# Rebalancing the attention phase of the cross-attention and MoE kernel: one-hot rows moved from GpSimd to VectorE, with GpSimd and ScalarE work re-ordered

A Trainium2 kernel in raw Bass, reviewed for correctness before it was run.

## The reference

~~~python
import numpy as np
import jax
import jax.numpy as jnp
def _softmax(x, axis=-1):
    return jax.nn.softmax(x, axis=axis)
def _gelu(x):
    return jax.nn.gelu(x, approximate=True)
def _silu(x):
    return jax.nn.silu(x)
def _sigmoid(x):
    return jax.nn.sigmoid(x)
def _layernorm(x, axis=-1, eps=1e-05):
    m = jnp.mean(x, axis=axis, keepdims=True)
    v = jnp.var(x, axis=axis, keepdims=True)
    return (x - m) / jnp.sqrt(v + eps)
def _scatter_add(tgt, idx, src, axis=0):
    return tgt.at[idx].add(src)
def _segment_sum(src, seg, n):
    return jax.ops.segment_sum(src, seg, n)
kernel_name = 'mk_xattn_ffn_d1_seqx_r4_4ec89c'
def setup_inputs(seed: int=0):
    np.random.seed(seed)
    _w = jnp.asarray
    def _rec_inputs():
        import jax
        import jax.numpy as jnp
        _rk = jax.random.key(seed)
        x = 7.22e-05 + 1 * jax.random.normal(jax.random.fold_in(_rk, 1), (16, 128, 256), jnp.float32)
        _lenS = 128 - jax.random.randint(jax.random.fold_in(_rk, 7), (16,), 0, max(1, 128 // 4) + 1, jnp.int32)
        _lenS2 = 128 - jax.random.randint(jax.random.fold_in(_rk, 8), (16,), 0, max(1, 128 // 4) + 1, jnp.int32)
        _ctx_1024P = jax.random.normal(jax.random.fold_in(_rk, 11), (16, 16, 256), jnp.float32)
        _ctx_1024c = jax.random.dirichlet(jax.random.fold_in(_rk, 511), 0.3 * jnp.ones((16,), jnp.float32), (16, 128))
        _ctx_1024t = jnp.einsum('bsk,bkd->bsd', _ctx_1024c, _ctx_1024P)
        _ctx_1024t = _ctx_1024t * jax.lax.rsqrt(jnp.mean(jnp.square(_ctx_1024t)) + 1e-12) * 0.953939
        ctx_1024 = 0.00191187 + 0.999416 * (_ctx_1024t + 0.3 * jax.random.normal(jax.random.fold_in(_rk, 611), (16, 128, 256), jnp.float32))
        return (x, ctx_1024)
    x, ctx_1024 = _rec_inputs()
    def _L0_xattn_setup():
        import jax, jax.numpy as jnp
        import numpy as np
        EPS = 1e-06
        def _rmsnorm(x, w, eps=EPS):
            x32 = x.astype(jnp.float32)
            var = jnp.mean(x32 * x32, axis=-1, keepdims=True)
            return (x32 * jax.lax.rsqrt(var + eps)).astype(x.dtype) * w
        key = jax.random.key(seed)
        ks = jax.random.split(key, 6)
        B, S, K, H = (4, 512, 64, 256)
        return {'hidden_states': jax.random.normal(ks[0], (B, S, H), jnp.float32), 'memory_state': jax.random.normal(ks[1], (B, K, H), jnp.float32), 'q_w': jax.random.normal(ks[2], (H, H), jnp.float32) * (1.0 / np.sqrt(H)), 'k_w': jax.random.normal(ks[3], (H, H), jnp.float32) * (1.0 / np.sqrt(H)), 'norm_w': jnp.ones((H,), jnp.float32), 'gate_w': jax.random.normal(ks[4], (H, H), jnp.float32) * 0.02, 'gate_b': jnp.zeros((H,), jnp.float32)}
    _L0_xattn_all = _L0_xattn_setup()
    _L0_xattn_in = {k: v for k, v in _L0_xattn_all.items() if k in ('q_w', 'k_w', 'norm_w', 'gate_w', 'gate_b')}
    del _L0_xattn_all
    def _L0_ffn_setup():
        import jax, jax.numpy as jnp
        import numpy as np
        S, B, D, E, C, FF = (512, 4, 256, 8, 512, 1024)
        N = S * B
        key = jax.random.key(seed)
        ks = jax.random.split(key, 7)
        return {'hidden_states': jax.random.normal(ks[0], (S, B, D), dtype=jnp.float32), 'combine_weights': jax.random.uniform(ks[1], (N, E), dtype=jnp.float32), 'top_idx': jax.random.randint(ks[2], (C, E), 0, N, dtype=jnp.int64), 'W1': jax.random.normal(ks[3], (E, D, FF), dtype=jnp.float32) * (1.0 / np.sqrt(D)), 'b1': jnp.zeros((E, FF), dtype=jnp.float32), 'W2': jax.random.normal(ks[4], (E, FF, D), dtype=jnp.float32) * (1.0 / np.sqrt(FF)), 'b2': jnp.zeros((E, D), dtype=jnp.float32)}
    _L0_ffn_all = _L0_ffn_setup()
    _L0_ffn_in = {k: v for k, v in _L0_ffn_all.items() if k in ('combine_weights', 'top_idx', 'W1', 'b1', 'W2', 'b2')}
    del _L0_ffn_all
    return {'x': x, 'ctx_1024': ctx_1024, 'L0_xattn_q_w': _L0_xattn_in['q_w'], 'L0_xattn_k_w': _L0_xattn_in['k_w'], 'L0_xattn_norm_w': _L0_xattn_in['norm_w'], 'L0_xattn_gate_w': _L0_xattn_in['gate_w'], 'L0_xattn_gate_b': _L0_xattn_in['gate_b'], 'L0_ffn_combine_weights': _L0_ffn_in['combine_weights'], 'L0_ffn_top_idx': _L0_ffn_in['top_idx'], 'L0_ffn_W1': _L0_ffn_in['W1'], 'L0_ffn_b1': _L0_ffn_in['b1'], 'L0_ffn_W2': _L0_ffn_in['W2'], 'L0_ffn_b2': _L0_ffn_in['b2']}
def reference(x, ctx_1024, L0_xattn_q_w, L0_xattn_k_w, L0_xattn_norm_w, L0_xattn_gate_w, L0_xattn_gate_b, L0_ffn_combine_weights, L0_ffn_top_idx, L0_ffn_W1, L0_ffn_b1, L0_ffn_W2, L0_ffn_b2):
    import jax
    import jax.numpy as jnp
    def _L0_xattn_ref(hidden_states, memory_state, q_w, k_w, norm_w, gate_w, gate_b):
        import jax, jax.numpy as jnp
        import numpy as np
        EPS = 1e-06
        def _rmsnorm(x, w, eps=EPS):
            x32 = x.astype(jnp.float32)
            var = jnp.mean(x32 * x32, axis=-1, keepdims=True)
            return (x32 * jax.lax.rsqrt(var + eps)).astype(x.dtype) * w
        B, S, H = hidden_states.shape
        K = memory_state.shape[1]
        scale = 1.0 / np.sqrt(H)
        normed = _rmsnorm(hidden_states, norm_w)
        v_pool = jnp.concatenate([normed, memory_state], axis=1)
        q = jnp.einsum('bsh,oh->bso', normed, q_w)
        k = jnp.einsum('bth,oh->bto', v_pool, k_w)
        logits = jnp.einsum('bsd,btd->bst', q, k) * scale
        local = jnp.tril(jnp.ones((S, S), bool))
        mask = jnp.concatenate([local, jnp.ones((S, K), bool)], axis=1)
        logits = jnp.where(mask[None], logits, -jnp.inf)
        attn = jax.nn.softmax(logits, axis=-1)
        h_tilde = jnp.einsum('bst,bth->bsh', attn, v_pool)
        alpha = jax.nn.sigmoid(jnp.einsum('bsh,oh->bso', hidden_states, gate_w) + gate_b)
        return (1.0 - alpha) * hidden_states + alpha * h_tilde
    def _L0_ffn_ref(hidden_states, combine_weights, top_idx, W1, b1, W2, b2):
        import jax, jax.numpy as jnp
        import numpy as np
        S, B, D, E, C, FF = (512, 4, 256, 8, 512, 1024)
        N = S * B
        s, b, d = hidden_states.shape
        x = hidden_states.reshape(-1, d)
        tok = top_idx.T
        gathered = x[tok]
        h = jax.nn.gelu(jnp.einsum('ecd,edf->ecf', gathered, W1) + b1[:, None, :])
        out_e = jnp.einsum('ecf,efd->ecd', h, W2) + b2[:, None, :]
        e_ids = jnp.arange(tok.shape[0])[:, None]
        w = combine_weights[tok, e_ids]
        weighted = (out_e * w[..., None]).reshape(-1, d)
        out = jnp.zeros_like(x).at[tok.reshape(-1)].add(weighted)
        return out.reshape(s, b, d)
    x = x + _L0_xattn_ref(_layernorm(x, axis=-1), ctx_1024, L0_xattn_q_w, L0_xattn_k_w, L0_xattn_norm_w, L0_xattn_gate_w, L0_xattn_gate_b)
    x = x + _L0_ffn_ref(_layernorm(x, axis=-1), L0_ffn_combine_weights, L0_ffn_top_idx, L0_ffn_W1, L0_ffn_b1, L0_ffn_W2, L0_ffn_b2)
    return x
_drawn_inputs = setup_inputs
def setup_inputs(seed=0):
    import zlib
    import numpy as np
    out = dict(_drawn_inputs(seed))
    spreads = {'L0_xattn_norm_w': (1.0, 0.6),
     'L0_xattn_gate_b': (0.0, 0.47),
     'L0_ffn_b1': (0.0, 0.1),
     'L0_ffn_b2': (0.0, 0.1)}
    factors = {}
    for name, (base, spread) in spreads.items():
        noise = np.random.default_rng([zlib.crc32(name.encode()), seed]).standard_normal(out[name].shape)
        drawn = base * np.exp(spread * noise) if base else spread * noise
        out[name] = jnp.asarray(drawn.astype(out[name].dtype))
    for name, factor in factors.items():
        out[name] = (out[name] * factor).astype(out[name].dtype)
    return out
~~~

## The kernel before

This version passed the check below.

Parts that the change does not touch are left out, as marked.

~~~python
import concourse.bass as bass
from concourse import mybir
from contextlib import ExitStack
def build_xattn_moe(nc, x_in, ctx_in, q_w, k_w, norm_w, gate_w, gate_b, comb_w, top_idx, W1, b1, W2, b2, out):
    F32, F32R, BF16, I32, U32 = (mybir.dt.float32, mybir.dt.float32r, mybir.dt.bfloat16,
                                 mybir.dt.int32, mybir.dt.uint32)
    ALU, ACT = mybir.AluOpType, mybir.ActivationFunctionType
    ds = bass.ds
    P = 128
    NB, S, H = x_in.shape
    N = NB * S
    KH = H // P
    NPAIR = NB // 2
    SCALE = float(H) ** -0.5
    C, NE = top_idx.shape
    FF = W1.shape[2]
    NF = FF // P
    NT = C // P
    ROW = H + NE
    LN_EPS, RMS_EPS = 1e-5, 1e-6
    PIECE = 512
    W1C = KH * FF
    WC = W1C + NF * H
    X_GROUPS = ((0, 2), (2, 4), (4, 6), (6, 10), (10, NB))
    IDX_PARTS = 8
    NCH = 4
    CH = WC // NCH
    DUP = 1024.0
    SKIP = 4096.0
    MASKED = -1e30
    LAST = 7
    NG = 4
    EARLY_PAIRS = NPAIR - 3
    EARLY = 2 * EARLY_PAIRS
    assert NPAIR == LAST + 1 and NE == LAST + 1
    ctx = ExitStack()
    with ctx:
        def sb(name, shape, dt=F32):
            return ctx.enter_context(nc.sbuf_tensor(name, shape, dt))
        def sem(name):
            return ctx.enter_context(nc.semaphore(name))
        rows_dram = nc.dram_tensor("token_rows", [N, ROW], F32, kind="Internal").ap()
# ... lines 43 to 126 left out
        banks = [ctx.enter_context(nc.psum_tensor(f"bank{i}", [P, 512], F32)) for i in range(8)]
# ... lines 128 to 237 left out
        def each_item(eng, body):
            body(0, 0, 0)
            with eng.Fori(0, 3) as i:
                body(2 * i + 1, 1, i)
                body(2 * i + 2, 0, i + 1)
            body(LAST, 1, 3)
        def each_pair(eng, body):
            body(0, 0, 0)
            with eng.Fori(0, 2) as i:
                body(2 * i + 1, 1, i)
                body(2 * i + 2, 0, i + 1)
            body(LAST - 2, 1, 2)
            body(LAST - 1, 0, 3)
            body(LAST, 1, 3)
        def has_second_next(pair):
            return not isinstance(pair, int) or pair + 2 < NPAIR
        def has_third_next(pair):
            return not isinstance(pair, int) or pair + 3 < NPAIR
        def steps_before(e):
            return NF * e
# ... lines 258 to 263 left out
        def next_rows_at(e):
            return 5 if is_first(e) else 4
        def is_first(item):
            return isinstance(item, int) and item == 0
        def is_last(item):
            return isinstance(item, int) and item == LAST
        def w_chunk(e, c):
            if c < KH:
                return W1[ds(e, 1), c * P:(c + 1) * P, :].rearrange("e p f -> p (e f)")
            t = NF // (NCH - KH)
            return W2[ds(e, 1), (c - KH) * t * P:(c - KH + 1) * t * P, :].rearrange("e (f p) d -> p (e f) d", p=P)
        def w_chunk_dst(c):
            dst = w_raw[:, c * CH:(c + 1) * CH]
            return dst if c < KH else dst.rearrange("p (f d) -> p f d", d=H)
        @block.sync
        def _(sp):
# ... lines 280 to 315 left out
            for r in range(NPAIR):
                sp.wait_ge(x2_rdy, r + 1)
                sp.dma_start(out_v[:, 2 * r:2 * r + 2, :], x2[:, r % 2, :, :]).then_inc(x2_out[r % 2], 16)
                if r + 3 < NPAIR:
                    sp.wait_ge(pv_mm, r + 2)
                    load_ctx(r + 3)
                if r == LAST:
                    for b in range(2):
                        sp.wait_ge(last_xn[b], 1)
# ... lines 325 to 328 left out
                if r + 3 < IDX_PARTS:
                    load_lists(r + 2)
                if r == LAST - 1:
                    for t in range(NT):
                        sp.wait_ge(first_rows_in[t], 16)
                    for late in (LAST - 2, LAST - 1):
                        sp.wait_ge(xn_rdy, 2 * late + 2)
                        sp.dma_start(rows_v[:, 2 * late:2 * late + 2, 0:H], xn2[:, late % 2, :, :])\
                            .then_inc(xn_out[late % 2], 16)
                    sp.wait_ge(onehot_rdy, NB - EARLY)
                    load_lists(IDX_PARTS - 1)
                if r == NPAIR // 2 - 1:
                    sp.wait_ge(ident_rdy, 2)
                    zeros = causal[:, S:2 * S].rearrange("p (b c) -> p b c", b=1).broadcast_to([P, NB - EARLY, S])
                    for j in range(KH):
                        sp.dma_start(rows_v[:, EARLY:NB, j * S:(j + 1) * S], zeros).then_inc(zeros_in, 16)
                if r % 2 == 1:
                    sp.wait_ge(wlo0_rdy, r + 1)
# ... lines 347 to 354 left out
        def _(pool):
            g = nc.gpsimd
            g.memset(junk[:, :], 0.0).then_inc(warm_rdy, 1)
            g.memset(ident[:, :], 0.0).then_inc(consts, 1)
            g.memset(ones_row[:, :], 1.0).then_inc(ones_rdy, 1)
            g.memset(half_neg[:, :, :], -0.5).then_inc(consts, 1)
            g.memset(causal[:, :], 0.0).then_inc(consts, 1)
            pool.wait_ge(consts, 3)
            g.affine_select(out=ident[:, :], in_=ident[:, :], compare_op=ALU.not_equal, fill=1.0, base=0,
                            pattern=[[-1, P]], channel_multiplier=1).then_inc(ident_rdy, 1)
            g.affine_select(out=causal[:, 0:S], in_=causal[:, 0:S], compare_op=ALU.is_ge, fill=-MASKED, base=0,
                            pattern=[[-1, S]], channel_multiplier=1).then_inc(ident_rdy, 1)
            g.iota(tok_i[:, :], pattern=[[S, NB - EARLY]], base=EARLY * S, channel_multiplier=1).then_inc(tok_rdy, 1)
            def x_powers(b0, b1_, n):
                pool.wait_ge(st_x, n)
                g.tensor_tensor(pow_out[:, :, b0:b1_], pow_in[:, :, b0:b1_], half_neg[:, :, b0:b1_], ALU.pow)\
                    .then_inc(pow_rdy, 1)
            def hn_shifts(b0, b1_, powers):
                pool.wait_ge(pow_rdy, powers)
                g.tensor_tensor(hn_shift[:, b0:b1_], neg_mean[:, b0:b1_], pow_out[:, 1, b0:b1_], ALU.mult)\
                    .then_inc(hs_rdy, 1)
            def normed_rows(p, s):
                pool.wait_ge(hn_rdy, 2 * p + 2)
                g.tensor_tensor(normed[:, s, :, :], hn[:, s, :, :],
                                norm_w_bc.rearrange("p (b h) -> p b h", b=1).broadcast_to([P, 2, H]), ALU.mult)\
                    .then_inc(n_rdy, 1)
            idx = bass.IndirectOffsetOnAxis
            x_powers(0, 2, 1)
            x_powers(2, 4, 2)
            hn_shifts(2, 4, 2)
            x_powers(4, 6, 3)
            hn_shifts(4, 6, 3)
            pool.wait_ge(bc_rdy, 1)
            normed_rows(0, 0)
            x_powers(6, 10, 4)
            hn_shifts(6, 10, 4)
            def rstd(r, s):
                pool.wait_ge(ve_rdy, r + 1)
                g.tensor_tensor(rstd2[:, s, :], var_eps[:, s, :], half_neg[:, 0, 0:2], ALU.pow).then_inc(rstd_rdy, 1)
            def one_hot(b):
                g.tensor_scalar(onehot[:, b - EARLY, :], list0_f, tok_f[:, b - EARLY:b - EARLY + 1], None, ALU.is_equal).then_inc(onehot_rdy, 1)
            def gather_first_rows(tiles):
                pool.wait_ge(comb_in, 16)
                pool.wait_ge(idx_in, 16)
                pool.wait_ge(zeros_in, 16 * KH)
                for s in range(2):
                    pool.wait_ge(xn_out[s], 16 + 16 * ((EARLY_PAIRS + 1 - s) // 2))
                for t in tiles:
                    g.indirect_dma_start(xg[:, 0, t, :], None, rows_dram, list_of(0, t)).then_inc(first_rows_in[t], 16)
            def expert0_lo(p):
                pool.wait_ge(whi_rdy, p + 1)
                col = ds(p * PIECE, PIECE)
                g.tensor_tensor(w_lo[:, 0, col], w_raw[:, col], w_hi[:, 0, col].bitcast(F32), ALU.subtract)\
                    .then_inc(wlo0_rdy, 1)
            def attention(p, s):
                pool.wait_ge(h_rdy, 2 * p + 2)
                g.tensor_tensor(x_plus_h[:, s, :], x_all[:, ds(p * (2 * H), 2 * H)],
                                h[:, s, :, :].rearrange("p b h -> p (b h)"), ALU.add).then_inc(xh_rdy, 1)
                if not is_last(p):
                    if not is_first(p):
                        pool.wait_ge(pv_mm, p)
                        take_waits(pool)
                    normed_rows(p + 1, 1 - s)
                if not is_first(p) and not is_last(p):
                    pool.wait_ge(x2_rdy, p)
                    if p == 1:
                        pool.wait_ge(tok_rdy, 2)
                        pool.wait_ge(list0_rdy, 1)
                    one_hot(EARLY + p - 1)
                if p >= LAST - 1:
                    gather_first_rows(range(0, NT // 2) if p == LAST - 1 else range(NT // 2, NT))
                if is_first(p):
                    x_powers(10, NB, 5)
                    hn_shifts(10, NB, 5)
                else:
                    rstd(p - 1, 1 - s)
                if p < LAST - 1:
                    expert0_lo(p)
            def list_of(e, t):
                return idx(idx_all[:, t, e:e + 1].bitcast(U32), 0)
            for p in range(NPAIR):
                attention(p, p % 2)
            def last_rstd(b):
                pool.wait_ge(ve_rdy, NPAIR + b)
                g.tensor_tensor(rstd2[:, 1, b:b + 1], var_eps[:, 1, b:b + 1], half_neg[:, 0, 0:1], ALU.pow)\
                    .then_inc(rstd_rdy, 1)
            for b in range(2):
                last_rstd(b)
            flat = out.rearrange("b s h -> (b s) h")
            def gather_rows(e, s):
                for t in range(NT):
                    g.indirect_dma_start(xg[:, s, t, :], None, rows_dram, list_of(e, t)).then_inc(xg_in[s], 16)
            def gather_sums(e):
                for t in range(NT):
                    g.indirect_dma_start(accg[:, t, :], None, flat, list_of(e, t)).then_inc(acc_in[t], 16)
            def scatter_sums(e):
                for t in range(NT):
                    pool.wait_ge(acc_in[t], 16 * e + 16)
                    take_waits(pool)
                for t in range(NT):
                    pool.wait_ge(new_rdy, NT * e + t + 1)
                    take_waits(pool)
                    g.indirect_dma_start(flat, idx(sidx[:, t:t + 1].bitcast(U32), 0), newrow[:, t, :], None,
                                         bounds_check=N - 1, oob_is_err=False).then_inc(scat, 16)
            for s in range(2):
                pool.wait_ge(xn_out[s], 16 * (NPAIR // 2) + 16 + 16 * s)
                pool.wait_ge(x2_out[s], 16 * (NPAIR // 2) + 16)
            gather_rows(1, 1)
            pool.wait_ge(pv_mm, NPAIR)
            g.memset(seen, 1.0).then_inc(consts, 1)
            pool.wait_ge(consts, 4)
            for t in range(NT):
                g.affine_select(out=seen[:, t, :], in_=seen[:, t, :], compare_op=ALU.is_ge, fill=DUP, base=-t,
                                pattern=[[1, C]], channel_multiplier=-NT).then_inc(seen_rdy, 1)
# ... lines 469 to 478 left out
            for e in range(NE):
                expert(e, e % 2)
            scatter_sums(LAST)
            pool.wait_ge(scat, 16 * NT * NE)
        @block.scalar
        def _(act):
# ... lines 485 to 499 left out
            def query(p):
                act.wait_ge(q_mm, p + 1)
                a.activation(qT[:, :, :], ps_q, ACT.Copy, scale=-SCALE).then_inc(q_ev, 1)
            def context_transposed(p, s):
                act.wait_ge(cT_mm, p + 1)
                a.copy(keysT[:, s, :, :, S:2 * S].rearrange("p b k t -> p k b t"), ps_cT).then_inc(cT_ev, 1)
# ... lines 506 to 511 left out
            def normalised_x2(r, s, use):
                act.wait_ge(xn_out[s], 16 * use + 16)
                act.wait_ge(shift_rdy, r + 1)
                for b in range(2):
                    a.activation(xn2[:, s, b, :], x2[:, s, b, :], ACT.Identity, bias=shift2[:, s, b:b + 1],
                                 scale=rstd2[:, s, b:b + 1]).then_inc(xn_rdy, 1)
            def hn_rows(p, s):
                if not (isinstance(p, int) and p == 1):
                    act.wait_ge(n_rdy, p - 1)
                act.wait_ge(hn_rdy, 2 * p)
                act.wait_ge(hs_rdy, p if isinstance(p, int) else 4)
                for b in range(2):
                    a.activation(hn[:, s, b, :], x_all[:, ds((2 * p + b) * H, H)], ACT.Identity,
                                 bias=hn_shift[:, ds(2 * p + b, 1)], scale=pow_out[:, 1, ds(2 * p + b, 1)])\
                        .then_inc(hn_rdy, 1)
            def expert0_hi(p):
                col = ds(p * PIECE, PIECE)
                a.copy(w_hi[:, 0, col], w_raw[:, col]).then_inc(whi_rdy, 1)
            def attention(p, s, use):
                if is_last(p):
                    act.wait_ge(xn_rdy, 2 * p - 2)
                    act.wait_ge(q_mm, NPAIR)
                    a.copy(late_hi[0], xn2[:, s, :, :]).then_inc(late_hi_rdy, 1)
                for b in range(2):
                    act.wait_ge(log_rdy, 2 * p + b + 1)
                    a.activation(probs[:, b, :], probs[:, b, :], ACT.Exp, bias=neg_mx[:, b:b + 1], scale=-1.0,
                                 accum_out=rsum[:, b:b + 1]).then_inc(exp_rdy, 1)
                if is_first(p):
                    hn_transposed(1, 1)
                    hn_rows(2, 0)
                elif has_second_next(p):
                    hn_transposed(p + 2, s)
                act.wait_ge(pT_mm, p + 1)
                a.copy(probsT, ps_pT).then_inc(pT_ev, 1)
                if is_first(p):
                    act.wait_ge(hnT_lo_rdy, 2)
                    normed_transposed(1, 1)
                elif has_second_next(p):
                    normed_transposed(p + 2, s)
                act.wait_ge(gate_rdy, 2 * p + 2)
                a.activation(gate_t, gate_t, ACT.Tanh, scale=0.5).then_inc(tanh_rdy, 1)
                if not is_last(p):
                    query(p + 1)
                    context_transposed(p + 1, 1 - s)
                if is_first(p):
                    hn_transposed(2, 0)
                    normed_transposed(2, 0)
                    for c in range(NCH):
                        act.wait_ge(w_in[c], 16)
                expert0_hi(p)
                if is_last(p):
                    act.wait_ge(setup_mm, 4)
                    a.copy(biasT[:, :], banks[0][:, 0:NE * NF]).then_inc(setup_ev, 1)
                    a.activation(table_junk[:, :], junk[:, 0:2], ACT.Gelu_apprx_tanh)
                if has_third_next(p):
                    hn_rows(p + 3, 1 - s)
                if not is_first(p):
                    normalised_x2(p - 1, 1 - s, use if s == 1 else use - 1)
                if is_first(p):
                    act.wait_ge(list0_mm, 1)
                    a.copy(list0_f, ps_list[:, :]).then_inc(list0_rdy, 1)
                if is_last(p):
                    act.wait_ge(xn_rdy, 2 * p)
                    a.copy(late_hi[1], xn2[:, 1 - s, :, :]).then_inc(late_hi_rdy, 1)
            M_high(0)
            hn_transposed(0, 0)
            M_high(1)
            act.wait_ge(hnT_lo_rdy, 1)
            normed_transposed(0, 0)
            act.wait_ge(bc_mm, 1)
            a.copy(vec_bc[:, :], banks[7][:, :]).then_inc(bc_rdy, 1)
            query(0)
            context_transposed(0, 0)
            hn_rows(1, 1)
            act.wait_ge(setup_mm, 3)
            a.copy(gateT_hi[:, :, :], ps_gate).then_inc(setup_ev, 1)
            each_pair(act, attention)
            act.wait_ge(shift_rdy, NPAIR)
            a.activation(xn_last[:, 0, :], x2[:, 1, 0, :], ACT.Identity, bias=shift2[:, 1, 0:1], scale=rstd2[:, 1, 0:1])\
                .then_inc(last_xn[0], 1)
            for b in range(2):
                act.wait_ge(shift_rdy, NPAIR + b)
                a.activation(late_hi[2][:, b, :], x2[:, 1, b, :], ACT.Identity, bias=shift2[:, 1, b:b + 1],
                             scale=rstd2[:, 1, b:b + 1]).then_inc(late_hi_rdy, 1)
# ... lines 596 to 600 left out
            def expert(e, s, use):
                for f in range(NF):
                    bias = biasT[:, ds(e * NF + f, 1)]
                    if is_last(e) and f == NF - 1:
                        for part in range(2):
                            c = half_slots(part)
                            if part == 0:
                                act.wait_ge(last_up_half, 1)
                            else:
                                act.wait_ge(up_mm, steps_until(e))
                            a.activation(g32[:, f % NG, c], ps_up_last[part][:, c], ACT.Gelu_apprx_tanh, bias=bias)
                            a.activation(g_hi[f % NG][:, c], ps_up_last[part][:, c], ACT.Gelu_apprx_tanh, bias=bias)\
                                .then_inc(last_g_half if part == 0 else g_rdy, 1)
                        continue
                    act.wait_ge(up_mm, steps_before(e) + f + 1)
                    a.activation(g32[:, f % NG, :], ps_up[f % 2][:, :], ACT.Gelu_apprx_tanh, bias=bias)
                    a.activation(g_hi[f % NG], ps_up[f % 2][:, :], ACT.Gelu_apprx_tanh, bias=bias).then_inc(g_rdy, 1)
                    if not is_last(e):
                        if f % 2 == 0:
                            act.wait_ge(w_in[f // 2], 16 * e + 32)
# ... lines 621 to 626 left out
        def _(dve):
# ... lines 628 to 642 left out
            def x_variances(b0, b1_):
                dve.wait_ge(x_steps, steps[0])
                v.tensor_scalar(neg_mean[:, b0:b1_], mv[:, b0:b1_, 0], -1.0, None, ALU.mult)
                v.tensor_scalar(pow_in[:, 0, b0:b1_], mv[:, b0:b1_, 1], LN_EPS, None, ALU.add)
                v.tensor_scalar(pow_in[:, 1, b0:b1_], mv[:, b0:b1_, 1], 1.0 + RMS_EPS, LN_EPS * RMS_EPS,
                                ALU.mult, ALU.add).then_inc(st_x, 1)
# ... lines 649 to 658 left out
            def hn_rows(p, s):
                for b in range(2):
                    v.tensor_scalar(hn[:, s, b, :], x_all[:, ds((2 * p + b) * H, H)], mvf[:, ds(4 * p + 2 * b, 1)],
                                    pow_out[:, 1, ds(2 * p + b, 1)], ALU.subtract, ALU.mult).then_inc(hn_rdy, 1)
            def h_rows(p, s, reused=True):
                if reused:
                    dve.wait_ge(xh_rdy, p - 1)
                    dve.wait_ge(diff_rdy, 2 * p - 2)
                for b in range(2):
                    v.tensor_scalar(h[:, s, b, :], x_all[:, ds((2 * p + b) * H, H)], mvf[:, ds(4 * p + 2 * b, 1)],
                                    pow_out[:, 0, ds(2 * p + b, 1)], ALU.subtract, ALU.mult).then_inc(h_rdy, 1)
            def M_low(m):
                dve.wait_ge(setup_ev, m + 1)
                v.scalar_tensor_tensor(M_lo[:, m, :], ps_log[m], norm_wT[:, m:m + 1], M_hi[:, m, :].bitcast(F32),
                                       ALU.mult, ALU.subtract).then_inc(setup_lo, 1)
            def hnT_low(p, s):
                if isinstance(p, int) and p < 2:
                    dve.wait_ge(hnT_hi_rdy, p + 1)
                else:
                    dve.wait_ge(nT_ev, 2 * p + 2)
                v.tensor_tensor(hnT_lo[:, s, :, :], ps_hnT.rearrange("p k b t -> p k (b t)"),
# ... lines 680 to 697 left out
            x_variances(6, 10)
            dve.wait_ge(ident_rdy, 2)
            def gateT_low():
                dve.wait_ge(setup_ev, 3)
                v.tensor_tensor(gateT_lo[:, :, :], ps_gate, gateT_hi[:, :, :].bitcast(F32), ALU.subtract)\
                    .then_inc(setup_lo, 1)
            def finish_diff(p, s):
                for b in range(2):
                    if b == 0:
                        dve.wait_ge(pv_mm, p + 1)
                        dve.wait_ge(ri_rdy, p + 1)
                    v.scalar_tensor_tensor(diff[:, b, :], ps_pv[:, b, :], rinv[:, b:b + 1], h[:, s, b, :],
                                           ALU.mult, ALU.subtract).then_inc(diff_rdy, 1)
            def mix(p):
                dve.wait_ge(tanh_rdy, p + 1)
                dve.wait_ge(diff_rdy, 2 * p + 2)
                d = diff[:, :, :].rearrange("p b h -> p (b h)")
                v.scalar_tensor_tensor(d, gate_t, 1.0, d, ALU.add, ALU.mult).then_inc(mix_rdy, 1)
            def residual(p, s, use):
                dve.wait_ge(mix_rdy, p + 1)
                dve.wait_ge(xh_rdy, p + 1)
                dve.wait_ge(x2_out[s], 16 * use + 16)
                v.scalar_tensor_tensor(x2[:, s, :, :].rearrange("p b h -> p (b h)"),
                                       diff[:, :, :].rearrange("p b h -> p (b h)"), 0.5, x_plus_h[:, s, :],
                                       ALU.mult, ALU.add).then_inc(x2_rdy, 1)
            def stats2(p, s):
                dve.wait_ge(x2_rdy, p + 1)
                for b in range(2):
                    v.bn_stats(bn6b[:, b, :], x2[:, s, b, :]).then_inc(st2, 1)
            def aggr2(p, s):
                for b in range(2):
                    dve.wait_ge(st2, 4 * p + b + 1)
                    take_waits(dve)
                    v.bn_aggr(mv2[:, s, b, :], bn6b[:, b, :]).then_inc(st2, 1)
                dve.wait_ge(st2, 4 * p + 4)
                v.tensor_scalar(var_eps[:, s, :], mv2[:, s, :, 1], LN_EPS, None, ALU.add).then_inc(ve_rdy, 1)
            def shift(r, s):
                dve.wait_ge(rstd_rdy, r + 1)
                v.scalar_tensor_tensor(shift2[:, s, :], mv2[:, s, :, 0], -1.0, rstd2[:, s, :], ALU.mult, ALU.mult)\
                    .then_inc(shift_rdy, 1)
            def attention(p, s, use):
                last_use = use if s == 1 else use - 1
                if not is_first(p):
                    finish_diff(p - 1, 1 - s)
                    dve.wait_ge(pT_mm, p)
                for b in range(2):
                    if is_first(p) and b == 1:
                        gateT_low()
                    dve.wait_ge(log_mm, 2 * p + b + 1)
                    take_waits(dve)
                    v.tensor_tensor_reduce(out=probs[:, b, :], in0=ps_log[b], in1=causal[:, :], scale=1.0,
                                           scalar=3.0e38, op0=ALU.add, op1=ALU.min, accum_out=neg_mx[:, b:b + 1])\
                        .then_inc(log_rdy, 1)
                if not is_first(p):
                    mix(p - 1)
                    residual(p - 1, 1 - s, last_use)
                else:
                    dve.wait_ge(tok_rdy, 1)
                    v.tensor_copy(tok_f[:, :], tok_i[:, :]).then_inc(tok_rdy, 1)
                    dve.wait_ge(idx_in, 16)
                    v.tensor_copy(idx_f[:, :], idx_all[:, :, :].rearrange("p t e -> p (t e)")).then_inc(idx_rdy, 1)
                    hnT_low(1, 1)
                if isinstance(p, int) and p == X_GROUPS[-1][0] // 2:
                    x_rms(10, NB, 5)
                dve.wait_ge(gate_mm, p + 1)
                if isinstance(p, int):
                    dve.wait_ge(x_steps, steps[0])
                if is_first(p):
                    dve.wait_ge(bc_rdy, 1)
                else:
                    dve.wait_ge(mix_rdy, p)
                for b in range(2):
                    v.scalar_tensor_tensor(gate_t[:, b * H:(b + 1) * H], ps_gate[:, b, :], rms[:, ds(2 * p + b, 1)],
                                           gate_b_bc, ALU.mult, ALU.add).then_inc(gate_rdy, 1)
                if is_first(p):
                    h_rows(1, 1, False)
                    x_stats(10, NB, 4)
                else:
                    stats2(p - 1, 1 - s)
                if has_second_next(p):
                    hnT_low(p + 2, s)
                if is_first(p):
                    x_variances(10, NB)
                else:
                    aggr2(p - 1, 1 - s)
                    if not is_last(p):
                        h_rows(p + 1, 1 - s)
                dve.wait_ge(exp_rdy, 2 * p + 2)
                v.reciprocal(rinv[:, :], rsum[:, :]).then_inc(ri_rdy, 1)
                if is_last(p):
                    dve.wait_ge(late_hi_rdy, 1)
                    dve.wait_ge(xn_rdy, 2 * LAST - 2)
                    v.tensor_tensor(late_lo[0], xn2[:, s, :, :], late_hi[0].bitcast(F32), ALU.subtract)\
                        .then_inc(late_lo_rdy, 1)
                if is_first(p):
                    x_rms(4, 10, 4)
                    dve.wait_ge(x_steps, steps[0])
                elif not is_last(p):
                    shift(p - 1, 1 - s)
                    dve.wait_ge(pow_rdy, 5)
            each_pair(dve, attention)
            last_s = (NPAIR - 1) % 2
            def last_pair_mixed(b):
                if b == 0:
                    dve.wait_ge(last_pv_half, 1)
                else:
                    dve.wait_ge(pv_mm, NPAIR)
                v.scalar_tensor_tensor(diff[:, b, :], ps_pv_last[b], rinv[:, b:b + 1], h[:, last_s, b, :],
# ... lines 806 to 812 left out
                v.scalar_tensor_tensor(x2[:, last_s, b, :], diff[:, b, :], 0.5, x_plus_h[:, last_s, b * H:(b + 1) * H],
                                       ALU.mult, ALU.add).then_inc(last_half if b == 0 else x2_rdy, 1)
            def last_pair_variance(b):
                if b == 0:
                    dve.wait_ge(last_half, 1)
                else:
                    dve.wait_ge(x2_rdy, NPAIR)
                v.bn_stats(bn6b[:, b, :], x2[:, last_s, b, :]).then_inc(st2, 1)
                dve.wait_ge(st2, 4 * LAST + 2 * b + 1)
                v.bn_aggr(mv2[:, last_s, b, :], bn6b[:, b, :]).then_inc(st2, 1)
                dve.wait_ge(st2, 4 * LAST + 2 * b + 2)
                v.tensor_scalar(var_eps[:, last_s, b:b + 1], mv2[:, last_s, b, 1:2], LN_EPS, None, ALU.add)\
                    .then_inc(ve_rdy, 1)
            def last_pair_shift(b):
                dve.wait_ge(rstd_rdy, NPAIR + b)
                v.scalar_tensor_tensor(shift2[:, last_s, b:b + 1], mv2[:, last_s, b, 0:1], -1.0,
                                       rstd2[:, last_s, b:b + 1], ALU.mult, ALU.mult).then_inc(shift_rdy, 1)
            dve.wait_ge(mix_rdy, NPAIR - 1)
            dve.wait_ge(ri_rdy, NPAIR)
# ... lines 832 to 839 left out
            dve.wait_ge(late_hi_rdy, 2)
            dve.wait_ge(xn_rdy, 2 * LAST)
            v.tensor_tensor(late_lo[1], xn2[:, 1 - last_s, :, :], late_hi[1].bitcast(F32), ALU.subtract)\
                .then_inc(late_lo_rdy, 1)
            last_pair_shift(1)
            dve.wait_ge(shift_rdy, NPAIR + 1)
            v.tensor_scalar(xn_last[:, 1, :], x2[:, last_s, 1, :], rstd2[:, last_s, 1:2], shift2[:, last_s, 1:2],
                            ALU.mult, ALU.add).then_inc(last_xn[1], 1)
# ... lines 848 to 864 left out
            def add_bias(e, tiles):
                dve.wait_ge(fac_rdy, e + 1)
                for t in tiles:
                    dve.wait_ge(acc_in[t], 16 * e + 16)
                    v.scalar_tensor_tensor(accg[:, t, :], b2_bc[:, ds(e * H, H)], factor[:, t:t + 1], accg[:, t, :],
                                           ALU.mult, ALU.add).then_inc(accb_rdy, 1)
            def new_sums(e, tiles):
# ... lines 872 to 877 left out
            def slot_total(e, t):
                v.scalar_tensor_tensor(junk[:, :], rows_by_expert[:, ds(e, 1), :].rearrange("p a c -> p (a c)"),
                                       idx_f[:, ds(t * NE + e, 1)], seen[:, t, :], ALU.is_equal, ALU.mult,
                                       accum_out=total[:, t:t + 1]).then_inc(tot_rdy, 1)
            def expert(e, s, use):
                for f in range(NF):
                    part = f
                    if f == 1 and not is_first(e):
                        new_sums(e - 1, range(NT))
                    if is_last(e) and f == NF - 1:
                        for part in range(2):
                            c = half_slots(part)
                            if part == 0:
                                dve.wait_ge(last_g_half, 1)
                            else:
                                dve.wait_ge(g_rdy, steps_until(e))
                            v.tensor_tensor(g_lo[f % NG][:, c], g32[:, f % NG, c], g_hi[f % NG][:, c].bitcast(F32),
                                            ALU.subtract).then_inc(last_glo_half if part == 0 else glo_rdy, 1)
                        continue
                    dve.wait_ge(g_rdy, steps_before(e) + f + 1)
                    v.tensor_tensor(g_lo[f % NG], g32[:, f % NG, :], g_hi[f % NG].bitcast(F32), ALU.subtract)\
                        .then_inc(glo_rdy, 1)
                    if not is_last(e):
                        col = slice(part * PIECE, (part + 1) * PIECE)
                        dve.wait_ge(whi_rdy, 8 * e + 8 + part + 1)
                        v.tensor_tensor(w_lo[:, 1 - s, col], w_raw[:, col], w_hi[:, 1 - s, col].bitcast(F32),
                                        ALU.subtract).then_inc(wlo_rdy, 1)
                        if part == next_rows_at(e) + 1:
                            x_lo_part(e + 1, 1 - s)
                    totals_at = (2, 3, 4, 5) if is_first(e) else (1, 2, 3, 4)
                    if part in totals_at:
                        n = totals_at.index(part)
                        if is_first(e) and n == 0:
                            dve.wait_ge(idxrows_in, 16 * IDX_PARTS)
                            dve.wait_ge(idx_rdy, 1)
                            dve.wait_ge(seen_rdy, NT)
                        if not is_first(e):
                            dve.wait_ge(tot_rdy, NT * e + n)
                        elif n:
                            dve.wait_ge(tot_rdy, n)
                        slot_total(e, n)
                    if part == NF - 3:
                        dve.wait_ge(tot_rdy, NT * e + NT)
                        v.tensor_tensor(factor[:, :], total[:, :],
                                        xg[:, s, :, ds(e + H, 1)].rearrange("p t a -> p (t a)"), ALU.mult)\
                            .then_inc(fac_rdy, 1)
                        v.tensor_scalar(skip_f[:, :], total[:, :], DUP, SKIP, ALU.is_ge, ALU.mult).then_inc(skip_rdy, 1)
# ... lines 925 to 943 left out
        def _(pe):
# ... lines 945 to 1067 left out
            def late_rows(n, b, part, first=False, last_one=False):
                pe.wait_ge(onehot_rdy, 2 * n + b + 1)
                for k in range(KH):
                    last = t_.matmul(ps_xT[k][:, :], part[n][:, b, k * P:(k + 1) * P], onehot[:, 2 * n + b, :],
# ... lines 1072 to 1102 left out
            def up(e, s, f):
# ... lines 1104 to 1119 left out
                if is_last(e) and f == NF - 1:
                    for part in range(2):
                        cols = half_slots(part)
                        for k in range(KH):
                            c = slice(k * FF + f * P, k * FF + (f + 1) * P)
                            last = three_passes(ps_up_last[part][:, cols], w_hi[:, s, c], w_lo[:, s, c],
                                                x_hi[:, s, k, cols], x_lo[:, s, k, cols], k == 0, k == KH - 1)
                        last.then_inc(last_up_half if part == 0 else up_mm, 1)
                    return
                for k in range(KH):
# ... lines 1130 to 1133 left out
            def last_downs(s):
                for t in range(NT):
                    for f in range(NF - 3, NF):
                        if f < NF - 1:
                            pe.wait_ge(glo_rdy, steps_before(LAST) + f + 1)
                        elif t < NT // 2:
                            pe.wait_ge(last_glo_half, 1)
                        else:
                            pe.wait_ge(glo_rdy, steps_until(LAST))
                        g = slice(t * P, (t + 1) * P)
                        c = slice(W1C + f * H, W1C + (f + 1) * H)
# ... lines 1145 to 1177 left out
_INS = ['x', 'ctx_1024', 'L0_xattn_q_w', 'L0_xattn_k_w', 'L0_xattn_norm_w', 'L0_xattn_gate_w', 'L0_xattn_gate_b',
        'L0_ffn_combine_weights', 'L0_ffn_top_idx', 'L0_ffn_W1', 'L0_ffn_b1', 'L0_ffn_W2', 'L0_ffn_b2']
def kernel(**inputs):
# ... lines 1181 to 1186 left out
    for name in _INS:
        a = _np.ascontiguousarray(inputs[name])
        arrays[f"in_{name}_dram"] = a
        args.append(nc.dram_tensor(f"in_{name}_dram", a.shape, _mybir.dt.from_np(a.dtype), kind="ExternalInput").ap())
    args.append(nc.dram_tensor("out_0_dram", inputs["x"].shape, _mybir.dt.float32, kind="ExternalOutput").ap())
# ... lines 1192 to 1195 left out
~~~

## The change

The change takes the six one-hot comparisons that place late token rows off GpSimd and issues them on VectorE, between the logits and the residual of each pair. The freed GpSimd stream is re-paced. Its add waits for the earlier shift, normalised rows follow the residual, the expert-0 low parts run one pair later, and the first-row gathers are split anew over the last two pairs. ScalarE evacuates the next pair's transposed context before the gate's tanh, so the next logits can start sooner.

~~~diff
--- before.py
+++ after.py
@@ -390,10 +390,8 @@
             hn_shifts(6, 10, 4)
             def rstd(r, s):
                 pool.wait_ge(ve_rdy, r + 1)
                 g.tensor_tensor(rstd2[:, s, :], var_eps[:, s, :], half_neg[:, 0, 0:2], ALU.pow).then_inc(rstd_rdy, 1)
-            def one_hot(b):
-                g.tensor_scalar(onehot[:, b - EARLY, :], list0_f, tok_f[:, b - EARLY:b - EARLY + 1], None, ALU.is_equal).then_inc(onehot_rdy, 1)
             def gather_first_rows(tiles):
                 pool.wait_ge(comb_in, 16)
                 pool.wait_ge(idx_in, 16)
                 pool.wait_ge(zeros_in, 16 * KH)
@@ -407,30 +405,31 @@
                 g.tensor_tensor(w_lo[:, 0, col], w_raw[:, col], w_hi[:, 0, col].bitcast(F32), ALU.subtract)\
                     .then_inc(wlo0_rdy, 1)
             def attention(p, s):
                 pool.wait_ge(h_rdy, 2 * p + 2)
+                if p > 1:
+                    pool.wait_ge(shift_rdy, p - 1)
                 g.tensor_tensor(x_plus_h[:, s, :], x_all[:, ds(p * (2 * H), 2 * H)],
                                 h[:, s, :, :].rearrange("p b h -> p (b h)"), ALU.add).then_inc(xh_rdy, 1)
+                if p == LAST - 1:
+                    gather_first_rows(range(1))
+                if is_last(p):
+                    gather_first_rows(range(1, NT - 1))
                 if not is_last(p):
                     if not is_first(p):
                         pool.wait_ge(pv_mm, p)
+                        pool.wait_ge(x2_rdy, p)
                         take_waits(pool)
                     normed_rows(p + 1, 1 - s)
-                if not is_first(p) and not is_last(p):
-                    pool.wait_ge(x2_rdy, p)
-                    if p == 1:
-                        pool.wait_ge(tok_rdy, 2)
-                        pool.wait_ge(list0_rdy, 1)
-                    one_hot(EARLY + p - 1)
-                if p >= LAST - 1:
-                    gather_first_rows(range(0, NT // 2) if p == LAST - 1 else range(NT // 2, NT))
                 if is_first(p):
                     x_powers(10, NB, 5)
                     hn_shifts(10, NB, 5)
                 else:
+                    if not is_last(p):
+                        expert0_lo(p - 1)
                     rstd(p - 1, 1 - s)
-                if p < LAST - 1:
-                    expert0_lo(p)
+                if is_last(p):
+                    gather_first_rows(range(NT - 1, NT))
             def list_of(e, t):
                 return idx(idx_all[:, t, e:e + 1].bitcast(U32), 0)
             for p in range(NPAIR):
                 attention(p, p % 2)
@@ -547,13 +546,14 @@
                     act.wait_ge(hnT_lo_rdy, 2)
                     normed_transposed(1, 1)
                 elif has_second_next(p):
                     normed_transposed(p + 2, s)
+                if not is_last(p):
+                    context_transposed(p + 1, 1 - s)
                 act.wait_ge(gate_rdy, 2 * p + 2)
                 a.activation(gate_t, gate_t, ACT.Tanh, scale=0.5).then_inc(tanh_rdy, 1)
                 if not is_last(p):
                     query(p + 1)
-                    context_transposed(p + 1, 1 - s)
                 if is_first(p):
                     hn_transposed(2, 0)
                     normed_transposed(2, 0)
                     for c in range(NCH):
@@ -730,8 +730,11 @@
                     take_waits(dve)
                     v.bn_aggr(mv2[:, s, b, :], bn6b[:, b, :]).then_inc(st2, 1)
                 dve.wait_ge(st2, 4 * p + 4)
                 v.tensor_scalar(var_eps[:, s, :], mv2[:, s, :, 1], LN_EPS, None, ALU.add).then_inc(ve_rdy, 1)
+            def one_hot(n):
+                v.tensor_scalar(onehot[:, ds(n, 1), :].rearrange("p a c -> p (a c)"), list0_f, tok_f[:, ds(n, 1)], None,
+                                ALU.is_equal).then_inc(onehot_rdy, 1)
             def shift(r, s):
                 dve.wait_ge(rstd_rdy, r + 1)
                 v.scalar_tensor_tensor(shift2[:, s, :], mv2[:, s, :, 0], -1.0, rstd2[:, s, :], ALU.mult, ALU.mult)\
                     .then_inc(shift_rdy, 1)
@@ -748,8 +751,13 @@
                     v.tensor_tensor_reduce(out=probs[:, b, :], in0=ps_log[b], in1=causal[:, :], scale=1.0,
                                            scalar=3.0e38, op0=ALU.add, op1=ALU.min, accum_out=neg_mx[:, b:b + 1])\
                         .then_inc(log_rdy, 1)
                 if not is_first(p):
+                    if not is_last(p):
+                        if isinstance(p, int) and p == 1:
+                            dve.wait_ge(tok_rdy, 2)
+                            dve.wait_ge(list0_rdy, 1)
+                        one_hot(p - 1)
                     mix(p - 1)
                     residual(p - 1, 1 - s, last_use)
                 else:
                     dve.wait_ge(tok_rdy, 1)
~~~

## The check

The check is the build for the chip, then a run in the instruction-level simulator with its race detector on. The run must end, and the outputs must be finite and agree with the reference within bounds. The ways it can end:

A. it passes
B. a data race: two accesses to the same memory (SBUF, PSUM or DRAM) that nothing orders, a PSUM bank conflict among them
C. a semaphore race: a wait that different increments can meet, or an increment or clear that is not ordered with a wait and can change what the wait sees
D. deadlock or hang: instructions wait on each other for ever, whether the build finds the cycle, the simulator stops, or the run times out
E. NaN or inf turns up in an output or on the way
F. wrong values: finite, but they differ from the reference by more than the check allows
G. a read of memory that was never written or still holds another tile's data, or an access out of bounds
H. the build refuses the kernel: no space, an operand or instruction that the hardware rules do not allow, or a check of the builder such as low-precision accumulation
I. the chip stops the program with an error

## The review, before the run

**1. `list0_f`, the operand of the moved one-hot (least trusted).** ScalarE writes it once, near the end of `attention(0)`: `a.copy(list0_f, ps_list[:, :]).then_inc(list0_rdy, 1)`. It was read by GpSimd, whose pair loop is Python's `for p in range(NPAIR)`. There, `if p == 1: ... pool.wait_ge(list0_rdy, 1)` was really emitted.

The reader is now VectorE, whose stream is built by `each_pair`. That calls `body(0, 0, 0)`, then `body(2 * i + 1, ...)` and `body(2 * i + 2, ...)` inside `eng.Fori(0, 2)`, then the integers 5, 6 and 7. Pairs 1 to 4 therefore carry a loop expression for `p`.

The new guard is `if isinstance(p, int) and p == 1:`. The integer values of `p` are only 0, 5, 6 and 7, so the guard is never true. Neither `dve.wait_ge(tok_rdy, 2)` nor `dve.wait_ge(list0_rdy, 1)` enters the program. `one_hot(p - 1)` is still emitted, and it first runs at pair 1.

Another path could order the two. Before that one-hot, VectorE waits for `pv_mm` 1, `ri_rdy` 1, `pT_mm` 1 and `log_mm` 3 and 4. The pair-1 logits need `query(1)`, the pair-1 transposed keys and `context_transposed(1, 1)`. On ScalarE all of these come before the list copy.

After `query(1)` ScalarE still has:
- `hn_transposed(2, 0)` and `normed_transposed(2, 0)`;
- four `w_in` waits;
- `expert0_hi(0)` and `hn_rows(3, 1)`;
- the `list0_mm` wait and the copy itself.

So the waits shown do not put the copy before the one-hot. A `list0_rdy` wait in the unshown TensorE code ahead of `log_mm` 4 could. That would put the weight DMA on the path of the logits, which is unlikely. A bank reused after the pair-1 exponentials would come too late to help.

**2. `tok_f`.** VectorE wrote it in `attention(0)`, and its own wait is lost too. Later VectorE work feeds ScalarE and TensorE (`hnT_low(1, 1)`, then `normed_transposed(1, 1)`, then the pair-1 logits), and VectorE waits on that result. This appears covered transitively.

**3. `onehot` counts.** Pairs 1 to 6 give six increments, all from VectorE, at slots 0 to 5. SP waits for `NB - EARLY` = 6 and `late_rows` waits for `2 * n + b + 1`. The counts agree. The `ds(n, 1)` view gives [128, 512] and the scalar is [128, 1].

**4. `expert0_lo`.** `expert0_lo(p - 1)` for pairs 1 to 6 covers pieces 0 to 5, as before. SP at r = 5 waits for `wlo0_rdy` 6, met in GpSimd's pair 6. That needs `x2_rdy` 6, which SP has already seen. Any later VectorE piece follows `rstd_rdy` 6, which GpSimd issues after piece 5, so the count should not be met by the wrong increment.

**5. GpSimd's new waits.** `shift_rdy` ≥ p-1 is met by VectorE's pair p-1, through `rstd(p - 2)` in GpSimd's pair p-1. `x2_rdy` ≥ p needs no add of GpSimd later than `x_plus_h(p - 1)`. No cycle found.

**6. Split gathers.** Tile 0 goes at pair 6, tiles 1 and 2 at pair 7, and tile 3 after `rstd(6)`. SP at r = 6 waits for all four before it stores the late rows. `rstd(6)` needs `ve_rdy` 7, whose chain needs stores only up to r = 4. The gather needs `xn_out` 64 and 48, the early pairs' rows. SP should store pair 4's rows before its wait at r = 5, though that line is not shown.

**7. Earlier `context_transposed`.** The `keysT` slot was last read by the logits of pair p-1, which have finished. It would hang, for example, if `ps_cT` shared a bank with `ps_q` and TensorE waited for `q_ev` first. The bank map is not shown, but eight whole-bank or separate uses fit eight banks.

**8. `x_plus_h` reuse.** The slot rewritten at pair p was read by residual p-2. GpSimd waited for `x2_rdy` p-1 in the preceding pair. Safe.

**Numerics.** The comparison is unchanged. If the early read really loses, one-hot 0 would rest on stale or never-written contents.

Chances: A 0.13, B 0.70, C 0.02, D 0.06, E 0.01, F 0.03, G 0.03, H 0.02, I 0.00.

Forecast: B

## The result

The version failed with a data race.

~~~text
RaceCondition: Single-core race (core 0)
READ(idx_rows) without proper synchronization with prior op WRITE(idx_rows) which is Activation instruction #33, but this READ is only synchronized with Activation instructions through #29.
Prior Instruction I-841 : ACT TensorCopy wait:S[first_list_spread]>=1 out=[dt.float32@idx_rows_set+3584:[[4096, 128], [1, 512]]] in=[dt.float32@bank6_set:[[512, 128], [1, 512]]]  update:S[first_list_as_floats]++1
Current Instruction I-1514 : DVE TensorScalarPtr out=[dt.float32r@w_hi_set:R[DVE_tmp_1512][[8192, 128], [1, 512]]] in=[dt.float32@idx_rows_set+3584:[[4096, 128], [1, 512]], dt.float32@tok_f_set:R[DVE_tmp_1517][[6, 128], [1, 1]]] op0=AluOpType.is_equal reverse0=False op1=AluOpType.bypass reverse1=False apply_transpose=False is_tensor_scalar_addr=False is_scalar_tensor_tensor=False is_tensor_tensor_scan=False negate_second_output=False  update:S[one_hot_ready]++1
~~~

## The repair

A later version passed the same check. Against the failing version:

~~~diff
--- before.py
+++ after.py
@@ -747,21 +747,20 @@
                     if is_first(p) and b == 1:
                         gateT_low()
                     dve.wait_ge(log_mm, 2 * p + b + 1)
                     take_waits(dve)
                     v.tensor_tensor_reduce(out=probs[:, b, :], in0=ps_log[b], in1=causal[:, :], scale=1.0,
                                            scalar=3.0e38, op0=ALU.add, op1=ALU.min, accum_out=neg_mx[:, b:b + 1])\
                         .then_inc(log_rdy, 1)
                 if not is_first(p):
                     if not is_last(p):
-                        if isinstance(p, int) and p == 1:
-                            dve.wait_ge(tok_rdy, 2)
-                            dve.wait_ge(list0_rdy, 1)
+                        dve.wait_ge(tok_rdy, 2)
+                        dve.wait_ge(list0_rdy, 1)
                         one_hot(p - 1)
                     mix(p - 1)
                     residual(p - 1, 1 - s, last_use)
                 else:
                     dve.wait_ge(tok_rdy, 1)
                     v.tensor_copy(tok_f[:, :], tok_i[:, :]).then_inc(tok_rdy, 1)
                     dve.wait_ge(idx_in, 16)
                     v.tensor_copy(idx_f[:, :], idx_all[:, :, :].rearrange("p t e -> p (t e)")).then_inc(idx_rdy, 1)
                     hnT_low(1, 1)
~~~

## Why

**The fault.** VectorE's new guard never lets its two waits be emitted:

`if isinstance(p, int) and p == 1:`

On VectorE, `attention` is called through `each_pair(dve, attention)`. That gives `body(0, 0, 0)`, two trips of `eng.Fori(0, 2)` with `2 * i + 1` and `2 * i + 2`, then 5, 6 and 7. The integer values of `p` are 0, 5, 6 and 7. Pairs 1 to 4 carry a loop expression, so `isinstance(p, int)` is false there. Neither `dve.wait_ge(tok_rdy, 2)` nor `dve.wait_ge(list0_rdy, 1)` enters the program, while `one_hot(p - 1)` is still emitted.

Before the change the same test, `if p == 1:`, stood in GpSimd's stream. That stream runs `for p in range(NPAIR)` in Python, so 1 was a real integer and the waits were emitted.

**How the message arises.** The prior write is ScalarE's `a.copy(list0_f, ps_list[:, :])` in pair 0. The message shows it waiting on `first_list_spread` and updating `first_list_as_floats`. The current read is VectorE's `is_equal`, which updates `one_hot_ready` and reads the same bytes, `idx_rows_set+3584`. Its register-held addresses place it in the loop body; pairs 5 and 6 have integer slots.

It is the first body call of trip i = 0, pair 1. By pair 2, VectorE has passed pair 1's `dve.wait_ge(exp_rdy, 2 * p + 2)`, that is 4. The third and fourth `exp_rdy` increments are ScalarE instructions of pair 1, which follow the list copy in code order. So only the pair-1 read is open.

The gap between #29 and #33 fits the code, if the numbering counts ScalarE's compute instructions. Before the copy come `expert0_hi(0)`, one instruction, and `hn_rows(3, 1)`, two. That makes #30, #31 and #32, with the copy at #33. Then #29 would end `normed_transposed(2, 0)`. VectorE's pair-0 `hnT_low(2, 0)` waits for that with `dve.wait_ge(nT_ev, 2 * p + 2)`, that is 6. The body of `normed_transposed` is left out, so this count is an inference.

**The repair.** It drops the guard and emits both waits on every pair from 1 to 6. `dve.wait_ge(list0_rdy, 1)` is the line that removes the reported race. In the code shown only the list copy increments `list0_rdy`, so the read follows the write. That is a true ordering, not a silenced check. The count is never lowered in the code shown, so on later trips the wait is met at once.

`dve.wait_ge(tok_rdy, 2)` does not concern the reported bytes. It puts back the direct wait between VectorE's own `tensor_copy` into `tok_f` and the one-hot's scalar operand. Whether the checker would object without it is not settled, because a run with only one of the two waits is not shown.

The repair leaves the rest of the change alone: the GpSimd re-ordering, the split gathers, the later `expert0_lo` and the earlier `context_transposed`. All of it is in the version that passed.

## On a chip

It could do harm: the engines run independently and synchronise only through semaphores, as the Trainium skill's "Trainium Architecture — The Big Picture" states, so VectorE could compare against a list that ScalarE has not yet copied and build a wrong one-hot for late slot 0. In the code the copy stands behind four `w_in` waits, which makes a late copy possible. How the timing would fall on a chip was not run.

## The review in hindsight

The forecast was right, and the deciding step was to expand `each_pair` into the values that `p` takes: "The integer values of `p` are only 0, 5, 6 and 7, so the guard is never true." The review then asked whether another wait covered the copy, and found none in the code shown; the message agrees.

One small gap lies in that second step. Its list of what ScalarE still has after `query(1)` is true, but it names only the waits of VectorE's pair 1, so it leaves `hn_transposed(2, 0)` and `normed_transposed(2, 0)` looking unordered too. VectorE's pair-0 call `hnT_low(p + 2, s)` waits for `nT_ev` 6. The message's "through #29" fits an order that reaches the end of `normed_transposed(2, 0)`. The real gap is then `expert0_hi(0)`, `hn_rows(3, 1)` and the copy. The conclusion does not change.

The doubt left for a TensorE wait on `list0_rdy` was fair, as those lines are left out.

## What to carry to other kernels

When work moves from one engine's stream to another, check how each stream's loop is built: a Python test on the trip number that works in an unrolled `range` loop can be silently false where the trip number is a loop expression. List the integer values that the body really receives, and confirm that each guarded wait is emitted at least once before the access it protects. Where data is written once, a wait for a fixed value of a count that only grows can stand unguarded on every trip, as in the version that passed.
